# A change to a kernel

A Trainium2 kernel in Tile for eight cores. Each change is traced through the code before it is run; then its result is given, and at the end why.

## The inputs

From the reference program:

~~~python
kernel_name = 'mk_conv_attn_hybrid_d2_conv_nchw128_c48a10'
~~~

The reference program's inputs, by name, type and shape, before any split over the cores:

~~~text
x: bfloat16 [4, 128, 64, 64]
L0_conv_norm_w: bfloat16 [128]
L0_conv_norm_b: bfloat16 [128]
L0_conv_Wq: bfloat16 [128, 128]
L0_conv_bq: bfloat16 [128]
L0_conv_Wk: bfloat16 [128, 128]
L0_conv_bk: bfloat16 [128]
L0_conv_Wv: bfloat16 [128, 128]
L0_conv_bv: bfloat16 [128]
L0_conv_Wo: bfloat16 [128, 128]
L0_conv_bo: bfloat16 [128]
L1_attn_W_kv: bfloat16 [2048, 128]
L1_attn_q_proj: bfloat16 [8, 128]
L1_ffn_router_w: bfloat16 [128, 8]
L1_ffn_router_b: bfloat16 [8]
L1_ffn_expert_w: bfloat16 [8, 128, 128]
L1_ffn_expert_b: bfloat16 [8, 128]
~~~

## The kernel

This version passes the check below.

~~~python
import contextlib
import ml_dtypes
import numpy as np
import concourse.bass as bass
from concourse import mybir
ACT = mybir.ActivationFunctionType
OP = mybir.AluOpType
AX = mybir.AxisListType
BF = mybir.dt.bfloat16
F32 = mybir.dt.float32
U32 = mybir.dt.uint32
I32 = mybir.dt.int32
GROUPS = [list(range(8))]
C = 128
GROUP_UNITS = [[0, 1, 2], [3]]
BIG = 1.0e30
PB = 9
LIMIT = 3500.0
def input_shard_spec():
    return {"x": (("core_a", "core_b"), None, None, None)}
def const_tables():
    ident = np.eye(128, dtype=np.float32)
    gmat = np.kron(np.eye(32, dtype=np.float32), np.full((4, 4), 0.25, np.float32))
    hm = np.zeros((128, 8), np.float32)
    for j in range(4):
        for k in range(8):
            hm[32 * j + k, k] = 1.0
    first = np.ones((128, 128), np.float32)
    first[:, 0:96:12] = 0.0
    first[:, 96:128:4] = 0.0
    iota = np.tile(np.arange(8, dtype=np.float32), (128, 1))
    f = np.concatenate([ident, gmat, iota, first], axis=1)
    up = np.triu(np.ones((128, 128), np.float32))
    sel = np.zeros((128, 8, 128), np.float32)
    for e in range(8):
        sel[e, e, :] = 1.0
    b = np.concatenate([ident, up, 8.0 * up, np.full((128, 128), 8.0, np.float32), sel.reshape(128, 1024), hm], axis=1)
    pm = np.zeros((8, 128, 4, 8), np.float32)
    for p in range(8):
        for r in range(8):
            same = r // 2 == p // 2
            cur = same and p % 2 == 1 and r % 2 == 0
            pm[p, :, 0, r] = 1.0 if same else 0.0
            pm[p, :, 1, r] = 1.0 if cur else 0.0
            pm[p, :, 2, r] = 0.0 if same else -BIG
            pm[p, :, 3, r] = 0.0 if cur else -BIG
    return f, b.astype(ml_dtypes.bfloat16), pm.reshape(8 * 128, 32)
def kernel(tc, ins, outs):
    nc = tc.nc
    out = outs[0].rearrange("b c h w -> c b (h w)")
    x = ins["x"].rearrange("b c h w -> c (b h w)")
    ftab, btab, ptab = const_tables()
    ftab_d = nc.inline_tensor(ftab, name="ftab")
    btab_d = nc.inline_tensor(btab, name="btab")
    ptab_d = nc.inline_tensor(ptab, name="ptab")
    with (
        tc.tile_pool(name="const", bufs=1) as cp,
        tc.tile_pool(name="work", bufs=2) as wp,
        tc.tile_pool(name="psum", bufs=1, space=bass.MemoryType.PSUM) as pp,
    ):
        main = contextlib.ExitStack()
        main.enter_context(tc.block(schedule_with_timeline_sim=True))
        def ps_w(dt=F32):
            return pp.tile([128, 512], dt, name="w", tag="w", bufs=2)
        def ps_s():
            return pp.tile([128, 2, 512], F32, name="s", tag="s", bufs=2)
        def ps_o(k, dt=F32):
            return pp.tile([128, 512], dt, name="o%d" % k, tag="o%d" % k, bufs=1)
        xk = cp.tile([128, 4096], BF, name="xk")
        xq = cp.tile([128, 2048], BF, name="xq")
        for i in range(4):
            nc.sync.dma_start(xk[:, i * 1024:(i + 1) * 1024], x[:, i * 1024:(i + 1) * 1024])
        wq, wk, wv, wo = [cp.tile([128, 128], BF, name=n) for n in ("wq", "wk", "wv", "wo")]
        ft = cp.tile([128, 392], F32, name="ft")
        bt = cp.tile([128, 4 * 128 + 1024 + 8], BF, name="bt")
        nc.scalar.dma_start(bt[:, 0:128], btab_d[:, 0:128])
        for t, n in ((wq, "Wq"), (wk, "Wk"), (wv, "Wv"), (wo, "Wo")):
            nc.scalar.dma_start(t[:], ins["L0_conv_" + n][:, :])
        nc.scalar.dma_start(ft[:], ftab_d[:, :])
        idf, gmat, iota, first = ft[:, 0:128], ft[:, 128:256], ft[:, 256:264], ft[:, 264:392]
        idb, triu, tri8, ones8 = (bt[:, 128 * i:128 * i + 128] for i in range(4))
        sel = bt[:, 512:1536].rearrange("p (e f) -> p e f", e=8)
        hmask = bt[:, 1536:1544]
        vecs_b = cp.tile([128, 8], BF, name="vecs_b")
        cols = ("norm_w", "norm_b", "bq", "bv")
        for i, n in enumerate(cols):
            nc.sync.dma_start(vecs_b[:, i:i + 1], ins["L0_conv_" + n].rearrange("(p o) -> p o", o=1))
        bo_r = cp.tile([1, 128], BF, name="bo_r")
        nc.sync.dma_start(bo_r[:], ins["L0_conv_bo"].rearrange("(o p) -> o p", o=1))
        pid = nc.sync.partition_id()
        nc.sync.dma_start(xq[:, 0:512], x[:, bass.ds((pid % 2) * 1536, 512)])
        nc.sync.dma_start(bt[:, 128:1544], btab_d[:, 128:1544])
        nc.sync.dma_start(xq[:, 512:1536], x[:, bass.ds((pid % 2) * 1536 + 512, 1024)])
        nc.sync.dma_start(xq[:, 1536:2048], x[:, bass.ds((pid % 2) * 512 + 3072, 512)])
        pm = cp.tile([128, 4, 8], F32, name="pm")
        nc.sync.dma_start(pm[:].rearrange("p a b -> p (a b)"), ptab_d[bass.ds(pid * 128, 128), :])
        wkv = wp.tile([128, 8, 2, 128], BF, name="wkv", tag="ks", bufs=3)
        nc.sync.dma_start(wkv[:], ins["L1_attn_W_kv"].rearrange("(h d k) c -> d h k c", h=8, k=2))
        qp = cp.tile([8, 128], BF, name="qp")
        nc.sync.dma_start(qp[:], ins["L1_attn_q_proj"][:, :])
        rw_b = cp.tile([128, 8], BF, name="rw_b")
        nc.sync.dma_start(rw_b[:], ins["L1_ffn_router_w"][:, :])
        rb_b = cp.tile([128, 8], BF, name="rb_b")
        nc.sync.dma_start(rb_b[:], ins["L1_ffn_router_b"].rearrange("(o e) -> o e", o=1).broadcast_to([128, 8]))
        ew = cp.tile([128, 8, 128], BF, name="ew")
        nc.sync.dma_start(ew[:], ins["L1_ffn_expert_w"].rearrange("e d c -> d e c"))
        eb = cp.tile([8, 128], BF, name="eb")
        nc.sync.dma_start(eb[:], ins["L1_ffn_expert_b"][:, :])
        nhalf = cp.tile([128, 4], F32, name="nhalf")
        nc.vector.memset(nhalf[:], -0.5)
        ones1 = cp.tile([1, 128], BF, name="ones1")
        nc.vector.memset(ones1[:], 1.0)
        vecs = cp.tile([128, 8], F32, name="vecs")
        nc.vector.tensor_copy(vecs[:, 0:4], vecs_b[:, 0:4])
        nw, nb_ = vecs[:, 0:1], vecs[:, 1:2]
        zero = cp.tile([128, 640], BF, name="zero")
        nc.gpsimd.memset(zero[:], 0.0)
        def warm_up(n):
            wu = ps_s()
            for i in range(n):
                nc.tensor.matmul(wu[:, i % 2, :], lhsT=zero[:, 0:128], rhs=zero[:, 128:640], start=True, stop=True)
        warm_up(8)
        wT = cp.tile([128, 3, 128], BF, name="wT")
        tp = ps_w(BF)
        for i, w in enumerate((wq, wk, wv)):
            nc.tensor.transpose(tp[:, i * 128:(i + 1) * 128], w[:], idb)
        nc.scalar.copy(wT[:].rearrange("p a b -> p (a b)"), tp[:, 0:384])
        SC = 128.0 ** -0.5
        mp = ps_w()
        nc.tensor.matmul(mp[:, 0:128], lhsT=wT[:, 0, :], rhs=wT[:, 1, :], start=True, stop=True)
        nc.tensor.matmul(mp[:, 128:256], lhsT=wT[:, 2, :], rhs=wo[:], start=True, stop=True)
        msb = cp.tile([128, 128], F32, name="msb")
        wvo = cp.tile([128, 128], F32, name="wvo")
        nc.scalar.copy(msb[:], mp[:, 0:128])
        nc.scalar.copy(wvo[:], mp[:, 128:256])
        st = cp.tile([128, 8, 6], F32, name="st")
        for i in range(8):
            nc.vector.bn_stats(st[:, i, :], xk[:, i * 512:(i + 1) * 512])
        mv = cp.tile([128, 2], F32, name="mv")
        nc.vector.bn_aggr(mv[:], st[:].rearrange("p a b -> p (a b)"))
        m2 = cp.tile([128, 2], F32, name="m2")
        nc.vector.tensor_copy(m2[:, 0:1], mv[:, 0:1])
        nc.vector.scalar_tensor_tensor(out=m2[:, 1:2], in0=mv[:, 0:1], scalar=mv[:, 0:1], in1=mv[:, 1:2], op0=OP.mult, op1=OP.add)
        gps = ps_w()
        nc.tensor.matmul(gps[:, 0:2], lhsT=gmat, rhs=m2[:], start=True, stop=True)
        gs = cp.tile([128, 8], F32, name="gs")
        nc.vector.tensor_copy(gs[:, 0:2], gps[:, 0:2])
        nc.vector.tensor_tensor(out=gs[:, 2:3], in0=gs[:, 0:1], in1=gs[:, 0:1], op=OP.mult)
        nc.vector.scalar_tensor_tensor(out=gs[:, 3:4], in0=gs[:, 1:2], scalar=1e-5, in1=gs[:, 2:3], op0=OP.add, op1=OP.subtract)
        nc.gpsimd.tensor_tensor(out=gs[:, 4:5], in0=gs[:, 3:4], in1=nhalf[:, 0:1], op=OP.pow)
        av = cp.tile([128, 4], F32, name="av")
        nc.vector.tensor_tensor(out=av[:, 0:1], in0=gs[:, 4:5], in1=nw, op=OP.mult)
        nc.vector.tensor_tensor(out=av[:, 1:2], in0=gs[:, 0:1], in1=av[:, 0:1], op=OP.mult)
        nc.vector.tensor_tensor(out=av[:, 2:3], in0=nb_, in1=av[:, 1:2], op=OP.subtract)
        a_c, b_c = av[:, 0:1], av[:, 2:3]
        ga = cp.tile([128, 128], BF, name="ga")
        va = cp.tile([128, 128], BF, name="va")
        nc.vector.tensor_scalar(out=ga[:], in0=msb[:], scalar1=a_c, scalar2=SC, op0=OP.mult, op1=OP.mult)
        nc.vector.tensor_scalar(out=va[:], in0=wvo[:], scalar1=a_c, scalar2=None, op0=OP.mult)
        warm_up(8)
        qps = ps_w()
        nc.tensor.matmul(qps[:, 0:1], lhsT=wT[:, 1, :], rhs=vecs_b[:, 2:3], start=True, stop=False)
        nc.tensor.matmul(qps[:, 0:1], lhsT=msb[:], rhs=b_c, start=False, stop=True)
        qb = cp.tile([128, 1], F32, name="qb")
        nc.vector.tensor_scalar(out=qb[:], in0=qps[:, 0:1], scalar1=a_c, scalar2=SC, op0=OP.mult, op1=OP.mult)
        qt = cp.tile([128, 2048], BF, name="qt")
        def make_q(i):
            p = ps_w()
            nc.tensor.matmul(p[:], lhsT=ga[:], rhs=xq[:, i * 512:(i + 1) * 512], start=True, stop=True)
            nc.vector.tensor_scalar(out=qt[:, i * 512:(i + 1) * 512], in0=p[:], scalar1=a_c, scalar2=qb[:], op0=OP.mult, op1=OP.add)
        va_all = cp.tile([128, 32, 130], BF, name="va_all")
        nc.gpsimd.memset(va_all[:, :, 128:129], 1.0)
        def make_v(g):
            p = ps_w()
            for k in range(4):
                nc.tensor.matmul(p[:, k * 128:(k + 1) * 128], lhsT=xk[:, (4 * g + k) * 128:(4 * g + k + 1) * 128], rhs=va[:], start=True, stop=True)
            copy = nc.scalar.copy if g < 3 else nc.vector.tensor_copy
            copy(va_all[:, 4 * g:4 * g + 4, 0:128], p[:].rearrange("p (a b) -> p a b", a=4))
        onec = cp.tile([128, 1], BF, name="onec")
        nc.vector.memset(onec[:], 1.0)
        onem = cp.tile([128, 128], BF, name="onem")
        nc.vector.memset(onem[:], 1.0)
        kn = cp.tile([128, 1], F32, name="kn")
        unsafe = cp.tile([128, 4], F32, name="unsafe")
        sf0 = cp.tile([128, 1], F32, name="sf0")
        early = [True]
        def ps_g(k):
            return ps_o(k) if early[0] else ps_w()
        def key_norms():
            parts = []
            for i in range(8):
                sq = wp.tile([128, 2, 512], BF, name="sq", tag="p", bufs=PB)
                nc.scalar.activation(sq[:, 0, :], xk[:, i * 512:(i + 1) * 512], ACT.Square)
                parts.append(sq[:, 0, :])
            pk = ps_g(0)
            for i, part in enumerate(parts):
                for c in range(4):
                    q = 4 * i + c
                    nc.tensor.matmul(pk[:, q:q + 1], lhsT=part[:, c * 128:(c + 1) * 128], rhs=onec[:], start=True, stop=True)
            m = cp.tile([128, 1], F32, name="kmax")
            nc.vector.tensor_reduce(out=m[:], in_=pk[:, 0:32], axis=AX.X, op=OP.max)
            mb = cp.tile([128, 128], F32, name="kmaxb")
            nc.vector.tensor_copy(mb[:], m[:].broadcast_to([128, 128]))
            pr = ps_g(1)
            nc.tensor.matmul(pr[:, 0:128], lhsT=mb[:], rhs=idf, start=True, stop=True)
            nc.vector.tensor_reduce(out=kn[:], in_=pr[:, 0:128], axis=AX.X, op=OP.max)
        def guard(u):
            q = qt[:, u * 512:(u + 1) * 512]
            sq = wp.tile([128, 2, 512], BF, name="sq", tag="p", bufs=PB)
            nc.vector.tensor_tensor(out=sq[:, 0, :], in0=q, in1=q, op=OP.mult)
            pk = ps_g(0)
            nc.tensor.matmul(pk[:], lhsT=onem[:], rhs=sq[:, 0, :], start=True, stop=True)
            qn = wp.tile([128, 1], F32, name="qn")
            nc.vector.tensor_reduce(out=qn[:], in_=pk[:], axis=AX.X, op=OP.max)
            sf = sf0 if u == 0 else wp.tile([128, 1], F32, name="sf")
            nc.vector.tensor_scalar(out=sf[:], in0=qn[:], scalar1=kn[:], scalar2=LIMIT, op0=OP.mult, op1=OP.is_le)
            if u:
                nc.vector.tensor_scalar(out=q, in0=q, scalar1=sf[:], scalar2=None, op0=OP.mult)
            nc.vector.tensor_scalar(out=unsafe[:, u:u + 1], in0=sf[:], scalar1=-1.0, scalar2=1.0, op0=OP.mult, op1=OP.add)
        make_q(0)
        key_norms()
        guard(0)
        early[0] = False
        for g in range(3):
            make_v(g)
        crow = cp.tile([128, 128], F32, name="crow")
        def make_crow():
            bb = cp.tile([128, 128], F32, name="bb")
            nc.vector.tensor_copy(bb[:], b_c.broadcast_to([128, 128]))
            bvb = cp.tile([128, 128], BF, name="bvb")
            nc.vector.tensor_copy(bvb[:], vecs_b[:, 3:4].broadcast_to([128, 128]))
            cps = ps_w()
            nc.tensor.matmul(cps[:, 0:128], lhsT=bb[:], rhs=wvo[:], start=True, stop=False)
            nc.tensor.matmul(cps[:, 0:128], lhsT=bvb[:], rhs=wo[:], start=False, stop=False)
            nc.tensor.matmul(cps[:, 0:128], lhsT=ones1[:], rhs=bo_r[:], start=False, stop=True)
            nc.vector.tensor_copy(crow[:], cps[:, 0:128])
        t1 = cp.tile([128, 16, 128], F32, name="t1")
        def make_xt(i):
            p = ps_w(BF)
            for k in range(4):
                nc.tensor.transpose(p[:, k * 128:(k + 1) * 128], xq[:, (4 * i + k) * 128:(4 * i + k + 1) * 128], idb)
            nc.vector.tensor_tensor(
                out=t1[:, 4 * i:4 * i + 4, :], in0=p[:].rearrange("p (a b) -> p a b", a=4),
                in1=crow[:].unsqueeze(1).broadcast_to([128, 4, 128]), op=OP.add,
            )
        wkT = cp.tile([128, 8, 128], BF, name="wkT")
        wvT = cp.tile([128, 8, 128], BF, name="wvT")
        qsel = cp.tile([128, 4, 8, 32], BF, name="qsel")
        rbf = cp.tile([128, 8], F32, name="rbf")
        rwf = cp.tile([128, 8], F32, name="rwf")
        nc.gpsimd.memset(qsel[:], 0.0)
        def setup_rest():
            make_crow()
            yield
            for k in range(1, 4):
                make_q(k)
                yield
                guard(k)
                yield
            for k in range(4):
                make_xt(k)
                yield
            for kv, dst in ((0, wkT), (1, wvT)):
                for g in range(2):
                    p = ps_w(BF)
                    for k in range(4):
                        nc.tensor.transpose(p[:, k * 128:(k + 1) * 128], wkv[:, 4 * g + k, kv, :], idb)
                    nc.vector.tensor_scalar(out=dst[:, 4 * g:4 * g + 4, :].rearrange("p a b -> p (a b)"), in0=p[:], scalar1=0.5, scalar2=None, op0=OP.mult)
                    yield
            p = ps_w(BF)
            nc.tensor.transpose(p[:, 0:8], qp[:], idb[0:8, 0:8])
            for u in range(4):
                for i in range(2):
                    nc.vector.tensor_scalar(
                        out=qsel[:, u].rearrange("p (j i) m -> p j i m", i=2)[:, :, i, 2 * (u % 3) + i],
                        in0=p[:, 0:8].rearrange("p (j i) -> p j i", i=2)[:, :, i], scalar1=1.0, scalar2=None, op0=OP.mult,
                    )
            nc.gpsimd.tensor_copy(rbf[:], rb_b[:])
            nc.gpsimd.tensor_copy(rwf[:], rw_b[:])
        r0s = [cp.tile([128, 4, 4, 32], BF, name="r0_%d" % g) for g in range(2)]
        w0s = [cp.tile([128, 4 * len(us), 4, 32], BF, name="w0_%d" % g) for g, us in enumerate(GROUP_UNITS)]
        ptall = cp.tile([128, 16, 128], BF, name="ptall")
        mv2 = cp.tile([128, 16, 2], F32, name="mv2")
        ve2 = cp.tile([128, 16], F32, name="ve2")
        rs2 = cp.tile([128, 16], F32, name="rs2")
        t2bs = {}
        for t in r0s + w0s + [ptall]:
            nc.gpsimd.memset(t[:], 0.0)
        ssbs = [cp.tile([128, 512], F32, name="ssb%d" % g) for g in range(2)]
        ebase = cp.tile([128, 4], F32, name="ebase")
        nc.vector.memset(ebase[:], float(np.e))
        one1 = cp.tile([1, 1], F32, name="one1")
        nc.vector.memset(one1[:], 1.0)
        kss = {}
        vs = cp.tile([128, 16, 1024], BF, name="vs")
        zT1 = cp.tile([128, 4, 512], BF, name="zT1")
        def ln_stats(t, tag):
            s6 = wp.tile([128, 4, 6], F32, name="s6" + tag)
            mvt = wp.tile([128, 4, 2], F32, name="mv" + tag)
            for c in range(4):
                nc.vector.bn_stats(s6[:, c, :], t[:, c, :])
            for c in range(4):
                nc.vector.bn_aggr(mvt[:, c, :], s6[:, c, :])
            ve = wp.tile([128, 4], F32, name="ve" + tag)
            nc.vector.tensor_scalar(out=ve[:], in0=mvt[:, :, 1], scalar1=1e-5, scalar2=None, op0=OP.add)
            rs = wp.tile([128, 4], F32, name="rs" + tag)
            nc.gpsimd.tensor_tensor(out=rs[:], in0=ve[:], in1=nhalf[:], op=OP.pow)
            return mvt, rs
        def ln_apply(t, z, mvt, rs):
            for c in range(4):
                nc.vector.tensor_scalar(
                    out=z[:, c, :], in0=t[:, c, :], scalar1=mvt[:, c, 0:1], scalar2=rs[:, c:c + 1], op0=OP.subtract, op1=OP.mult,
                )
        def bcast_all(dst, src):
            with tc.collective(replica_groups=GROUPS, shared_outs=[dst], sems=1) as cc:
                (rv,) = cc.sems
                cc.remote_dma_broadcast_einops(dst, src, remote_sem=rv, repeat="R p f -> S p R f")
                cc.wait_inc(rv, 16, acquire=[dst])
        def front(item, p):
            kind, u, idx = item
            if kind == "k":
                nc.tensor.matmul(p, lhsT=wkT[:, idx, :], rhs=zT1[:, u, :], start=True, stop=True)
            else:
                c, g = idx // 2, idx % 2
                nc.tensor.matmul(p, lhsT=zT1[:, u, c * 128:(c + 1) * 128], rhs=wvT[:, 4 * g:4 * g + 4, :].rearrange("p a b -> p (a b)"), start=True, stop=True)
        def back(item, p):
            kind, u, idx = item
            th = wp.tile([128, 512], F32, name="th", tag="th", bufs=2)
            nc.scalar.activation(th[:], p, ACT.Tanh)
            if kind == "k":
                dst = kss[u][:, idx, :]
            else:
                dst = vs[:, 4 * u + idx // 2, (idx % 2) * 512:(idx % 2) * 512 + 512]
            nc.vector.scalar_tensor_tensor(out=dst, in0=th[:], scalar=1.0, in1=p, op0=OP.add, op1=OP.mult)
        oacc = {}
        def post1(u):
            t = t1[:, 4 * u:4 * u + 4]
            for a in range(2):
                o = oacc.pop((u, a))[:].rearrange("p (b f) -> p b f", b=2)
                rinv = wp.tile([128, 2], F32, name="rinv")
                nc.vector.reciprocal(out=rinv[:], in_=o[:, :, 128])
                for b in range(2):
                    c = 2 * a + b
                    nc.vector.scalar_tensor_tensor(
                        out=t[:, c, :], in0=o[:, b, 0:128], scalar=rinv[:, b:b + 1], in1=t[:, c, :], op0=OP.mult, op1=OP.add,
                    )
            yield
            mv1, rs1 = ln_stats(t, "a")
            yield
            yield
            z = wp.tile([128, 4, 128], BF, name="z1")
            ln_apply(t, z, mv1, rs1)
            yield
            pz = ps_w(BF) if u < 3 else ps_o(1, BF)
            for c in range(4):
                nc.tensor.transpose(pz[:, c * 128:(c + 1) * 128], z[:, c, :], idb)
            nc.vector.tensor_copy(zT1[:, u, :], pz[:])
            yield
            kss[u] = wp.tile([128, 8, 512], BF, name="ks", tag="ks", bufs=3)
            if u == 3:
                hold[0] = True
                yield from wide(3, "k")
                hold[0] = False
                scores(3, ps_w())
                yield
                yield from wide(3, "v")
                return
            items = [("k", u, h) for h in range(8)] + [("v", u, q) for q in range(8 if u < 2 else 0)]
            prev = None
            sc = 0
            for it in items + [None]:
                p = None
                if it is not None:
                    p = ps_w()
                    front(it, p[:])
                if prev is not None:
                    back(prev[0], prev[1][:])
                prev = (it, p)
                sc += 1
                if sc == (11 if u < 2 else 9):
                    scores(u, ps_w())
                yield
            if u == 2:
                while not staged[0]:
                    yield
                yield from wide(2, "v")
        hold, staged, vdone = [False], [False], set()
        def wide(u, kind):
            prev = None
            for k in (0, 2, 4, 6, None):
                p = None
                if k is not None:
                    p = ps_s()
                    for d in range(2):
                        front((kind, u, k + d), p[:, d, :])
                if prev is not None:
                    if kind == "k":
                        dst = kss[u][:, prev[0]:prev[0] + 2, :].rearrange("p a b -> p (a b)")
                    else:
                        dst = vs[:, 4 * u + prev[0] // 2, :]
                    nc.scalar.activation(dst, prev[1][:].rearrange("p a b -> p (a b)"), ACT.Silu, scale=2.0)
                prev = (k, p)
                if k is None and kind == "v":
                    vdone.add(u)
                if kind == "v" or k == 6:
                    yield
        def scores(u, sp):
            g = u // 3
            ssb = ssbs[g]
            for ii in range(2):
                for j in range(4):
                    nc.tensor.matmul(
                        sp[32 * j:32 * j + 32, :], lhsT=qsel[:, u, 2 * j + ii, :], rhs=kss[u][:, 2 * j + ii, :],
                        start=ii == 0, stop=ii == 1, tile_position=(0, 32 * j),
                    )
            if u % 3 == 0:
                nc.vector.tensor_copy(ssb[:], sp[:])
            else:
                nc.vector.tensor_tensor(out=ssb[:], in0=sp[:], in1=ssb[:], op=OP.add)
            if u == GROUP_UNITS[g][-1]:
                mloc = wp.tile([128, 1], F32, name="mloc")
                nc.vector.tensor_reduce(out=mloc[:], in_=ssb[:], axis=AX.X, op=OP.max)
                mall = wp.tile([128, 8, 1], F32, name="mall")
                bcast_all(mall[:], mloc[:])
                maxes[g] = (mloc, mall)
        maxes, ready = {}, {}
        flag = cp.tile([1, 1], F32, name="flag")
        flag_i = cp.tile([1, 1], I32, name="flag_i")
        run = {}
        def heads(g):
            units = GROUP_UNITS[g]
            nu = len(units)
            nch = 4 * nu
            w = 8 * nch
            r0, w0, ssb = r0s[g], w0s[g], ssbs[g]
            mloc, mall = maxes[g]
            mm = wp.tile([128, 2, 8], F32, name="mm")
            nc.vector.tensor_tensor(out=mm[:], in0=pm[:, 2:4, :], in1=mall[:].rearrange("p r o -> p o r").broadcast_to([128, 2, 8]), op=OP.add)
            mx = wp.tile([128, 2], F32, name="mx")
            nc.vector.tensor_reduce(out=mx[:], in_=mm[:], axis=AX.X, op=OP.max)
            px = ps_w()
            nc.tensor.transpose(px[0:1, 0:128], mloc[:], idf)
            nc.tensor.transpose(px[0:1, 128:256], mx[:, 0:1], idf)
            nc.tensor.transpose(px[0:1, 256:384], mx[:, 1:2], idf)
            row = wp.tile([1, 384], F32, name="row")
            nc.vector.tensor_copy(row[:], px[0:1, 0:384])
            yield
            mp = wp.tile([1, 4, 16, 2], F32, name="mp")
            nc.vector.memset(mp[:], 0.0)
            own, same, pre = (row[:, 128 * k:128 * k + 128].rearrange("p (j u i) -> p j u i", j=4, i=2) for k in range(3))
            nc.vector.tensor_reduce(out=mp[:, :, 0, :], in_=pre[:, :, 0:nu, :].rearrange("p j u i -> p j i u"), axis=AX.X, op=OP.max)
            if g == 0:
                mtot = cp.tile([1, 4, 2], F32, name="mtot")
                nc.vector.tensor_reduce(out=mtot[:], in_=same[:, :, 0:nu, :].rearrange("p j u i -> p j i u"), axis=AX.X, op=OP.max)
                run["m"] = mtot
            else:
                nc.vector.tensor_tensor(out=mp[:, :, 0, :], in0=mp[:, :, 0, :], in1=run["m"][:], op=OP.max)
            for u in range(1, nu):
                nc.vector.tensor_tensor(out=mp[:, :, u, :], in0=mp[:, :, u - 1, :], in1=own[:, :, u - 1, :], op=OP.max)
            py = ps_w()
            nc.tensor.matmul(py[:, 0:1], lhsT=mp[:].rearrange("p j u i -> p (j u i)"), rhs=one1[:], start=True, stop=True)
            mprev = wp.tile([128, 1], F32, name="mprev")
            nc.vector.tensor_copy(mprev[:], py[:, 0:1])
            yield
            mcum = wp.tile([128, 512], F32, name="mcum", tag="f", bufs=4)
            nc.vector.tensor_tensor_scan(out=mcum[:], data0=ssb[:], data1=ssb[:], initial=mprev[:], op0=OP.max, op1=OP.max)
            df = wp.tile([128, 512], F32, name="df", tag="f", bufs=4)
            nc.vector.tensor_tensor(out=df[:], in0=ssb[:], in1=mcum[:], op=OP.subtract)
            yield
            e = cp.tile([128, 512], BF, name="e%d" % g)
            nc.scalar.activation(e[:], df[:], ACT.Exp)
            yield
            pe = ps_w(BF)
            for c in range(4):
                nc.tensor.transpose(pe[:, c * 128:(c + 1) * 128], e[:, c * 128:(c + 1) * 128], idb)
            eT = cp.tile([128, 8, nu, 4], BF, name="eT%d" % g)
            for u in range(nu):
                nc.vector.tensor_copy(
                    eT[:].rearrange("p (j i) u c -> p u c j i", i=2)[:, u],
                    pe[:].rearrange("p (c j k) -> p c j k", c=4, j=4)[:, :, :, 2 * u:2 * u + 2],
                )
            eTf = eT[:].rearrange("p h u c -> p (h u c)")
            yield
            def prefix(src, row, tag):
                inc = wp.tile([128, 8, nch], F32, name="inc" + tag, tag="inc")
                tot = cp.tile([128, 8, nch], F32, name="tot%s%d" % (tag, g))
                tf = tot[:].rearrange("p h c -> p (h c)")
                flat = inc[:].rearrange("p h c -> p (h c)")
                nc.vector.tensor_copy(tf, src)
                nc.vector.tensor_tensor_scan(out=flat, data0=first[:, 96 * g:96 * g + w], data1=tf, initial=0.0, op0=OP.mult, op1=OP.add)
                msg = wp.tile([128, 9], F32, name="msg", tag="msg")
                nc.vector.tensor_copy(msg[:, 0:8], inc[:, :, nch - 1])
                nc.vector.tensor_reduce(out=msg[:, 8:9], in_=unsafe[:], axis=AX.X, op=OP.add)
                ball = wp.tile([128, 8, 9], F32, name="ball" + tag)
                bcast_all(ball[:], msg[:])
                if g == 1 and tag == "u":
                    nc.vector.tensor_reduce(out=flag[:, 0:1], in_=ball[0:1, :, 8], axis=AX.X, op=OP.add)
                    nc.vector.tensor_copy(flag_i[:], flag[:, 0:1])
                nc.vector.tensor_tensor(out=tf, in0=flat, in1=tf, op=OP.subtract)
                return tot, ball
            def pred(ball, tag):
                o = wp.tile([128, 2, 8], F32, name="pred" + tag)
                for row in ((0, 1) if g == 0 else (1,)):
                    tmp = wp.tile([128, 8, 8], F32, name="wtmp", tag="wtmp")
                    nc.vector.tensor_tensor(out=tmp[:], in0=ball[:, :, 0:8], in1=pm[:, row, :].unsqueeze(2).broadcast_to([128, 8, 8]), op=OP.mult)
                    nc.vector.tensor_reduce(out=o[:, row], in_=tmp[:].rearrange("p r f -> p f r"), axis=AX.X, op=OP.add)
                if g == 0:
                    keep = cp.tile([128, 8], F32, name="keep" + tag)
                    nc.vector.tensor_copy(keep[:], o[:, 0])
                    run[tag] = keep
                else:
                    nc.vector.tensor_tensor(out=o[:, 1], in0=o[:, 1], in1=run[tag][:], op=OP.add)
                return o[:, 1]
            pu = ps_w()
            nc.tensor.matmul(pu[:, 128:128 + w], lhsT=ones8, rhs=eTf, start=True, stop=True)
            nc.tensor.matmul(pu[:, 0:w], lhsT=tri8, rhs=eTf, start=True, stop=True)
            exu, ballu = prefix(pu[:, 128:128 + w], 0, "u")
            uf = wp.tile([128, 8, nch], F32, name="uf", tag="uf")
            nc.vector.tensor_tensor(out=uf[:].rearrange("p h c -> p (h c)"), in0=pu[:, 0:w], in1=exu[:].rearrange("p h c -> p (h c)"), op=OP.add)
            yield
            while g + 2 not in vdone:
                yield
            pW = ps_w()
            for c in range(nch):
                for h in range(8):
                    q = h * nch + c
                    nc.tensor.matmul(pW[:, q:q + 1], lhsT=vs[:, 12 * g + c, h * 128:(h + 1) * 128], rhs=eTf[:, q:q + 1], start=True, stop=True)
            exw, ballw = prefix(pW[:, 0:w], 1, "w")
            yield
            up = pred(ballu, "u")
            nc.vector.tensor_tensor(out=uf[:], in0=uf[:], in1=up.unsqueeze(2).broadcast_to([128, 8, nch]), op=OP.add)
            rf = wp.tile([128, 8, nu, 4], F32, name="rf", tag="rf")
            nc.vector.reciprocal(out=rf[:].rearrange("p h u c -> p (h u c)"), in_=uf[:].rearrange("p h c -> p (h c)"))
            for u in range(nu):
                nc.vector.tensor_scalar(
                    out=r0[:, :, :, 2 * u:2 * u + 2], in0=rf[:].rearrange("p (j i) u c -> p u c j i", i=2)[:, u],
                    scalar1=1.0, scalar2=None, op0=OP.mult,
                )
            yield
            pr = ps_w(BF)
            for c in range(4):
                nc.tensor.transpose(pr[:, c * 128:(c + 1) * 128], r0[:, c].rearrange("p j k -> p (j k)"), idb)
            rsum = cp.tile([128, 512], BF, name="rsum%d" % g)
            nc.vector.tensor_copy(rsum[:], pr[:])
            yield
            wpv = pred(ballw, "w")
            nc.vector.tensor_tensor(out=exw[:], in0=exw[:], in1=wpv.unsqueeze(2).broadcast_to([128, 8, nch]), op=OP.add)
            for u in range(nu):
                nc.vector.tensor_copy(
                    w0[:, 4 * u:4 * u + 4, :, 2 * u:2 * u + 2],
                    exw[:].rearrange("p (j i) (u c) -> p u c j i", i=2, u=nu)[:, u],
                )
            yield
            wT_ = cp.tile([128, nch, 128], BF, name="wT_%d" % g)
            for u in range(nu):
                pw = ps_w(BF)
                for c in range(4):
                    nc.tensor.transpose(pw[:, c * 128:(c + 1) * 128], w0[:, 4 * u + c].rearrange("p j k -> p (j k)"), idb)
                nc.vector.tensor_copy(wT_[:, 4 * u:4 * u + 4, :].rearrange("p a b -> p (a b)"), pw[:])
                yield
            ready[g] = (e, rsum, wT_)
        def warm(dst, n=1):
            for _ in range(n):
                nc.tensor.matmul(dst, lhsT=zero[:, 0:128], rhs=zero[:, 128:128 + dst.shape[-1]], start=False, stop=False, skip_group_check=True)
        def attn(units):
            e, rsum, wT_ = ready[units[0] // 3]
            items = [(u, c, j) for u in units for c in (0, 2) for j in (0, 2)]
            pos, rbds, pend = {}, {}, []
            def masks(u):
                rbd = wp.tile([128, 2, 512], BF, name="rbd")
                for k in range(2):
                    q = 2 * (u % 3) + k
                    nc.vector.tensor_scalar(out=rbd[:, k], in0=rsum[:], scalar1=hmask[:, q:q + 1], scalar2=None, op0=OP.mult)
                rbds[u] = rbd
            def outer(n, u, c, j):
                rbd = rbds[u]
                pa = ps_s()
                for k in range(2):
                    for d in range(2):
                        r = slice(32 * (j + d), 32 * (j + d) + 32)
                        nc.tensor.matmul(
                            pa[:, d, k * 256:(k + 1) * 256].rearrange("p (i t) -> p i t", i=2), lhsT=e[r, (c + k) * 128:(c + k + 1) * 128],
                            rhs=rbd[r, :, (c + k) * 128:(c + k + 1) * 128], start=True, stop=True, tile_position=(32 * (j + d), 0),
                        )
                am = wp.tile([128, 2, 4, 128], BF, name="am", tag="p", bufs=PB)
                amr = wp.tile([128, 2, 2, 256], BF, name="amr", tag="p", bufs=PB)
                nc.scalar.copy(amr[:].rearrange("p d k f -> p (d k f)"), pa[:].rearrange("p a b -> p (a b)"))
                src = amr[:].rearrange("p d k (i t) -> p (d k i) t", i=2)
                nc.vector.tensor_tensor(
                    out=am[:].rearrange("p a b t -> p (a b) t"), in0=src, in1=triu.unsqueeze(1).broadcast_to([128, 8, 128]), op=OP.mult,
                )
                pend.append((u, c, j, am))
            def weigh():
                u, c0, j, am = pend.pop(0)
                if c0 == 0 and j == 0:
                    pos[u] = ps_o(0)
                po = pos[u]
                for k in range(2):
                    c = c0 + k
                    oc = po[:, c * 128:(c + 1) * 128]
                    if j == 0:
                        nc.tensor.matmul(oc, lhsT=rsum[:, c * 128:(c + 1) * 128], rhs=wT_[:, 4 * (u % 3) + c, :], start=c == 0, stop=False, skip_group_check=True)
                    for h in range(4):
                        nc.tensor.matmul(oc, lhsT=am[:, h // 2, 2 * k + h % 2, :], rhs=vs[:, 4 * u + c, (2 * j + h) * 128:(2 * j + h + 1) * 128], start=False, stop=j == 2 and h == 3, skip_group_check=True)
                if c0 == 2 and j == 2:
                    t = t1[:, 4 * u:4 * u + 4]
                    nc.vector.tensor_tensor(out=t, in0=po[:].rearrange("p (c f) -> p c f", c=4), in1=t, op=OP.add)
                    t2b = wp.tile([128, 4, 128], BF, name="t2b", bufs=4)
                    nc.gpsimd.tensor_copy(t2b[:].rearrange("p a b -> p (a b)"), t.rearrange("p a b -> p (a b)"))
                    t2bs[u] = t2b
                    s6 = wp.tile([128, 4, 6], F32, name="s6b")
                    for c in range(4):
                        nc.vector.bn_stats(s6[:, c, :], t[:, c, :])
                    for c in range(4):
                        nc.vector.bn_aggr(mv2[:, 4 * u + c, :], s6[:, c, :])
                    nc.vector.tensor_scalar(out=ve2[:, 4 * u:4 * u + 4], in0=mv2[:, 4 * u:4 * u + 4, 1], scalar1=1e-5, scalar2=None, op0=OP.add)
                    nc.gpsimd.tensor_tensor(out=rs2[:, 4 * u:4 * u + 4], in0=ve2[:, 4 * u:4 * u + 4], in1=nhalf[:], op=OP.pow)
                    active.append(prep(u))
            masks(units[0])
            yield
            for n, it in enumerate(items):
                while hold[0]:
                    yield
                outer(n, *it)
                if it[1:] == (0, 2) and it[0] != units[-1]:
                    masks(it[0] + 1)
                if len(pend) > 2:
                    weigh()
                yield
            while pend:
                weigh()
                yield
        zTs, pTs = {}, {}
        def prep(u):
            yield
            z = wp.tile([128, 4, 128], F32, name="z2", tag="f", bufs=4)
            nb2 = wp.tile([128, 4], F32, name="nb2")
            nc.vector.scalar_tensor_tensor(out=nb2[:], in0=mv2[:, 4 * u:4 * u + 4, 0], scalar=-1.0, in1=rs2[:, 4 * u:4 * u + 4], op0=OP.mult, op1=OP.mult)
            for c in range(4):
                q = 4 * u + c
                if c != 1:
                    nc.scalar.activation(z[:, c, :], t1[:, q, :], ACT.Identity, scale=rs2[:, q:q + 1], bias=nb2[:, c:c + 1])
                else:
                    nc.vector.tensor_scalar(out=z[:, c, :], in0=t1[:, q, :], scalar1=mv2[:, q, 0:1], scalar2=rs2[:, q:q + 1], op0=OP.subtract, op1=OP.mult)
            yield
            pz = ps_w()
            for c in range(4):
                nc.tensor.transpose(pz[:, c * 128:(c + 1) * 128], z[:, c, :], idf)
            zTf = wp.tile([128, 512], F32, name="zTf", tag="f", bufs=4)
            nc.scalar.copy(zTf[:], pz[:])
            zT = wp.tile([128, 512], BF, name="z2T", bufs=4)
            nc.vector.tensor_copy(zT[:], zTf[:])
            zTs[u] = zT
            yield
            pl = ps_w()
            for c in range(4):
                nc.tensor.matmul(pl[:, c * 8:(c + 1) * 8], lhsT=zTf[:, c * 128:(c + 1) * 128], rhs=rwf[:], start=True, stop=True)
            lg = wp.tile([128, 4, 8], F32, name="lg")
            nc.vector.tensor_tensor(out=lg[:], in0=pl[:, 0:32].rearrange("p (c e) -> p c e", c=4), in1=rbf[:].unsqueeze(1).broadcast_to([128, 4, 8]), op=OP.add)
            mx = wp.tile([128, 4, 8], F32, name="mx8")
            ix = wp.tile([128, 4, 8], U32, name="ix8")
            for c in range(4):
                nc.vector.max(out=mx[:, c, :], in_=lg[:, c, :])
            d = wp.tile([128, 4], F32, name="d12")
            nc.vector.tensor_tensor(out=d[:], in0=mx[:, :, 1], in1=mx[:, :, 0], op=OP.subtract)
            ed = wp.tile([128, 4], F32, name="ed")
            nc.gpsimd.tensor_tensor(out=ed[:], in0=ebase[:], in1=d[:], op=OP.pow)
            for c in range(4):
                nc.vector.max_index(out=ix[:, c, :], in_max=mx[:, c, :], in_values=lg[:, c, :])
            ixf = wp.tile([128, 4, 2], F32, name="ixf")
            nc.vector.tensor_copy(ixf[:], ix[:, :, 0:2])
            oh = wp.tile([128, 2, 4, 8], F32, name="oh")
            for k in range(2):
                nc.vector.tensor_tensor(out=oh[:, k], in0=iota.unsqueeze(1).broadcast_to([128, 4, 8]), in1=ixf[:, :, k:k + 1].broadcast_to([128, 4, 8]), op=OP.is_equal)
            yield
            g = wp.tile([128, 4, 2], F32, name="g12")
            sd = wp.tile([128, 4], F32, name="sd")
            nc.vector.tensor_scalar(out=sd[:], in0=ed[:], scalar1=1.0, scalar2=None, op0=OP.add)
            nc.vector.reciprocal(out=g[:, :, 0], in_=sd[:])
            nc.vector.tensor_tensor(out=g[:, :, 1], in0=g[:, :, 0], in1=ed[:], op=OP.mult)
            for k in range(2):
                nc.vector.tensor_tensor(out=oh[:, k], in0=oh[:, k], in1=g[:, :, k:k + 1].broadcast_to([128, 4, 8]), op=OP.mult)
            nc.vector.tensor_tensor(out=ptall[:, 4 * u:4 * u + 4, 0:8], in0=oh[:, 0], in1=oh[:, 1], op=OP.add)
            yield
            pq = ps_w(BF)
            for c in range(4):
                nc.tensor.transpose(pq[:, c * 128:(c + 1) * 128], ptall[:, 4 * u + c, :], idb)
            pT = wp.tile([128, 512], BF, name="pT")
            nc.scalar.copy(pT[:], pq[:])
            pTs[u] = pT
        def experts():
            pend, pfs = [], {}
            def begin(u):
                pf = ps_o(1)
                pfs[u] = pf
                nc.tensor.matmul(pf[:], lhsT=eb[:], rhs=pTs[u][0:8, :], start=True, stop=False)
                for c in range(4):
                    nc.tensor.matmul(pf[:, c * 128:(c + 1) * 128], lhsT=t2bs[u][:, c, :], rhs=idb, start=False, stop=False)
            def gate(n, u, e_):
                pb = ps_s()
                for k in range(2):
                    nc.tensor.matmul(pb[:, k, :], lhsT=sel[:, e_ + k, :], rhs=pTs[u][:], start=True, stop=True)
                xe = wp.tile([128, 2, 512], BF, name="xe", tag="p", bufs=PB)
                src = pb
                if n % 4:
                    src = wp.tile([128, 2, 512], BF, name="gb", tag="p", bufs=PB)
                    nc.scalar.copy(src[:].rearrange("p a b -> p (a b)"), pb[:].rearrange("p a b -> p (a b)"))
                nc.vector.tensor_tensor(out=xe[:], in0=src[:], in1=zTs[u][:].unsqueeze(1).broadcast_to([128, 2, 512]), op=OP.mult)
                pend.append((u, e_, xe))
            def expert():
                u, e_, xe = pend.pop(0)
                if e_ == 0:
                    begin(u)
                pf = pfs[u]
                for k in range(2):
                    nc.tensor.matmul(pf[:], lhsT=ew[:, e_ + k, :], rhs=xe[:, k, :], start=False, stop=e_ + k == 7)
                if e_ == 6:
                    ob = wp.tile([128, 512], BF, name="ob")
                    nc.scalar.copy(ob[:], pf[:])
                    oall = wp.tile([128, 8, 512], BF, name="oall", tag="ks", bufs=3)
                    bcast_all(oall[:], ob[:])
                    for r in range(8):
                        t0 = (r % 2) * 1536 + u * 512 if u < 3 else 3072 + (r % 2) * 512
                        nc.sync.dma_start(out[:, r // 2, t0:t0 + 512], oall[:, r, :])
            n = 0
            for u in range(4):
                while u not in pTs:
                    if pend:
                        expert()
                    yield
                for e_ in range(0, 8, 2):
                    while hold[0]:
                        yield
                    gate(n, u, e_)
                    n += 1
                    if len(pend) > 2:
                        expert()
                    yield
            while pend:
                expert()
                yield
        s_tiles, av_queue, active, fast = {}, [], [], [True]
        def emit_s(t):
            if t < 64:
                u, g = t // 16, t % 16
                s = ps_s()
                for k in range(2):
                    kt = 2 * g + k
                    nc.tensor.matmul(s[:, k, :], lhsT=xk[:, kt * 128:(kt + 1) * 128], rhs=qt[:, u * 512:(u + 1) * 512], start=True, stop=True)
                s_tiles[t] = s
        def emit_exp(t):
            p = wp.tile([128, 2, 512], BF, name="p", tag="p", bufs=PB)
            scale = sf0[:] if fast[0] and t < 16 else 1.0
            nc.scalar.activation(p[:].rearrange("p a b -> p (a b)"), s_tiles.pop(t)[:].rearrange("p a b -> p (a b)"), ACT.Exp, scale=scale)
            av_queue.append((t, p))
        def emit_av():
            t, p = av_queue.pop(0)
            u, g = t // 16, t % 16
            for c in range(4):
                if g == 0 and c % 2 == 0:
                    oacc[(u, c // 2)] = ps_o(c // 2)
                o = oacc[(u, c // 2)]
                for k in range(2):
                    kt = 2 * g + k
                    nc.tensor.matmul(
                        o[:, (c % 2) * 256:(c % 2) * 256 + 129], lhsT=p[:, k, c * 128:(c + 1) * 128], rhs=va_all[:, kt, 0:129],
                        start=kt == 0 and c % 2 == 0, stop=kt == 31, skip_group_check=True,
                    )
            if g == 15:
                active.append(post1(u))
                advance()
        def advance():
            for g in list(active):
                if next(g, "done") == "done":
                    active.remove(g)
        def drain():
            while active:
                advance()
        def group(g):
            while g not in maxes:
                yield
            yield
            yield
            yield from heads(g)
        def stream():
            for g in range(2):
                while g not in ready:
                    yield
                yield from attn(GROUP_UNITS[g])
        emit_s(0)
        active.append(setup_rest())
        active.append(group(0))
        for t in range(64):
            emit_s(t + 1)
            emit_exp(t)
            lag = 6 if t < 8 else 4 if t < 10 else 2
            if 3 <= t + 3 < 8:
                make_v(t + 3)
            while len(av_queue) > (lag if t < 63 else 0):
                emit_av()
            if t >= 8:
                advance()
            if 52 <= t < 63:
                advance()
        staged[0] = True
        active.insert(0, active.pop())
        active.append(group(1))
        prio = set(active)
        att = stream()
        active.append(att)
        active.append(experts())
        while active:
            for g in list(active):
                for _ in range(2 if g in prio or g is att else 1):
                    if g in active and next(g, "done") == "done":
                        active.remove(g)
        main.close()
        def slow_stage1(u):
            make_q(u)
            make_xt(u)
            nm = wp.tile([2, 512], BF, name="nm")
            pn = ps_w()
            for c in range(4):
                m8 = wp.tile([128, 8], F32, name="m8")
                for i in range(8):
                    p = ps_s()
                    nc.tensor.matmul(p[:, 0, :], lhsT=qt[:, u * 512 + c * 128:u * 512 + (c + 1) * 128], rhs=xk[:, i * 512:(i + 1) * 512], start=True, stop=True)
                    nc.vector.tensor_reduce(out=m8[:, i:i + 1], in_=p[:, 0, :], axis=AX.X, op=OP.max)
                hl = wp.tile([128, 3], F32, name="hl")
                nc.vector.tensor_reduce(out=hl[:, 2:3], in_=m8[:], axis=AX.X, op=OP.max)
                nc.vector.tensor_scalar(out=hl[:, 2:3], in0=hl[:, 2:3], scalar1=-1.0, scalar2=None, op0=OP.mult)
                hb = wp.tile([128, 1], BF, name="hb")
                nc.vector.tensor_copy(hb[:], hl[:, 2:3])
                nc.vector.tensor_copy(hl[:, 0:1], hb[:])
                nc.vector.tensor_tensor(out=hl[:, 1:2], in0=hl[:, 2:3], in1=hl[:, 0:1], op=OP.subtract)
                nc.tensor.transpose(pn[0:2, c * 128:(c + 1) * 128], hl[:, 0:2], idf)
            nc.vector.tensor_copy(nm[:], pn[0:2, :])
            for t in range(16 * u, 16 * u + 16):
                s = ps_s()
                for k in range(2):
                    kt = 2 * (t % 16) + k
                    nc.tensor.matmul(s[:, k, :], lhsT=xk[:, kt * 128:(kt + 1) * 128], rhs=qt[:, u * 512:(u + 1) * 512], start=True, stop=False)
                    nc.tensor.matmul(s[:, k, :], lhsT=ones2[:], rhs=nm[:], start=False, stop=True)
                s_tiles[t] = s
                emit_exp(t)
                emit_av()
        ones2 = cp.tile([2, 128], BF, name="ones2")
        nc.vector.memset(ones2[:], 1.0)
        vdone.clear()
        fast[0] = False
        for state in (ready, maxes, pTs, zTs, t2bs, kss, run):
            state.clear()
        redo = nc.values_load(flag_i[0:1, 0:1], min_val=0, max_val=32)
        with tc.If(redo > 0):
            for u in range(4):
                slow_stage1(u)
                drain()
                if u >= 2:
                    for _ in heads(u - 2):
                        pass
            for units in GROUP_UNITS:
                for _ in attn(units):
                    pass
                drain()
            for _ in experts():
                pass
~~~

## The check

Each version is built for the chip and then run in the instruction-level simulator with its race detector on. The run must end, and the outputs must be finite and agree with the reference within bounds. A version can fail by a data race, a semaphore race, a deadlock, NaN or inf, wrong values, a read of memory that it has not written, or a refusal by the build. The simulator fills memory that was never written with NaN and refuses most reads of bytes that still belong to an earlier tile. Tile gives a tile its slot at its first write; tiles of one tag take their slots in the order in which the code first writes them, while other ready work may be reordered; a deadlock over slots is found when the kernel is built.

## Change 1, to the kernel above

~~~diff
--- before.py
+++ after.py
@@ -384,6 +384,7 @@
                 while not staged[0]:
                     yield
                 yield from wide(2, "v")
+        prio = set()
         hold, staged, vdone = [False], [False], set()
         def wide(u, kind):
             prev = None
@@ -615,7 +616,9 @@
                         nc.vector.bn_aggr(mv2[:, 4 * u + c, :], s6[:, c, :])
                     nc.vector.tensor_scalar(out=ve2[:, 4 * u:4 * u + 4], in0=mv2[:, 4 * u:4 * u + 4, 1], scalar1=1e-5, scalar2=None, op0=OP.add)
                     nc.gpsimd.tensor_tensor(out=rs2[:, 4 * u:4 * u + 4], in0=ve2[:, 4 * u:4 * u + 4], in1=nhalf[:], op=OP.pow)
-                    active.append(prep(u))
+                    p = prep(u)
+                    active.insert(0, p)
+                    prio.add(p)
             masks(units[0])
             yield
             for n, it in enumerate(items):
@@ -805,7 +808,7 @@
         staged[0] = True
         active.insert(0, active.pop())
         active.append(group(1))
-        prio = set(active)
+        prio.update(active)
         att = stream()
         active.append(att)
         active.append(experts())
~~~

### Trace

1. The diff, hunk by hunk.
 - Hunk 1: `prio = set()` is created before `hold`; a Python set, no memory.
 - Hunk 2: in `weigh()`, `active.append(prep(u))` becomes `active.insert(0, p)` plus `prio.add(p)`. It moves the emission order of the prep tiles, among them those of tags `f` (4 slots), `nb2`, `w` (PSUM, 2), `z2T` (4), `lg`, `oh`, `pT`, and of the `ptall` columns.
 - Hunk 3: `prio = set(active)` becomes `prio.update(active)`. Same name, no buffer.

2. Names. `weigh` is nested in `kernel`, and `prio` is bound there before any call. `p` inside `weigh` is local, and no later line of `weigh` uses it otherwise. No operand, shape or engine changes, and no wait is removed. What remains is order.

3. Fast path, the final `while active` loop. It walks `list(active)`, so a prep inserted during an `att` step starts in the next round, first, with two steps. prep has five yields, so six `next` calls finish it: three rounds. `att` also takes two steps a round, and a unit has 4 items, so p1 arrives about two rounds after p0. By then p0 has made four calls (through the `pl` block). In the following round p1 takes its first two calls and then p0 its last two, including `pT`. So pT_0 is written before pT_1, and likewise pT_1 before pT_2.

4. Do tags `f` or `w` run short in the fast path? prep holds one `f` tile across a yield (`z2`, then `zTf`). Two live preps plus `df` of heads(1) make three, and one extra inside a step makes four. The `w` tiles of prep are written and read within one step. No tile there waits for a reader emitted behind a full tag. `experts` holds at `while u not in pTs`, so Python order is respected as well.

5. Slow path, under `tc.If(redo > 0)`. It is built whatever the flag's value. `active` is empty after each `drain()`. Then `for units in GROUP_UNITS: for _ in attn(units): pass` runs attn([0,1,2]) to the end with no `advance()`. The inserts give [p0], then [p1, p0], then [p2, p1, p0]. Before the change the list was [p0, p1, p2].

6. `drain()` calls `advance()`, one `next` each in list order. Call 2: z2 of units 2, 1, 0, three `f` slots. Call 3: zTf of unit 2 takes the fourth slot; zTf of unit 1 takes the slot of z2 of unit 2, whose transposes are already emitted. `f` closes. `z2T` and `t2b` have `bufs=4`, enough for all four units.

7. Call 6: `pT = wp.tile([128, 512], BF, name="pT")`. It has no `bufs`, and pool `work` has `bufs=2`, so tag pT has two slots. First writes are now in the order pT_2, pT_1, pT_0, then pT_3 after attn([3]). The readers are `begin` and `gate`, all in `experts()`, emitted last.

8. Does the old order already overfill the tag? There the order is pT_0, pT_1, pT_2. pT_2 needs the readers of pT_0: experts of unit 0, which come first in `experts()` and use tags `s`, `p`, `o1`, not `w`. attn([3]) before them also needs no `w` tile. The scheduler may run them ahead of the pT_2 copy, so two slots suffice.

9. The new order: pT_2 and pT_1 fill both slots, and the copy into pT_0 waits for one of them to be released. Could units 1 or 2 be gated early? `gate` writes `pb = ps_s()`, tag `s`, through `lhsT=sel[...], rhs=pTs[u][:]`. The first such tile in `experts()` is unit 0's, and its first write reads pT_0. Tiles of one tag are first written in code order, so no `pb` of unit 1 or 2 can precede it. `begin` likewise writes `pf = ps_o(1)`, tag `o1` with one slot, unit 0 first.

10. The cycle: pT_0's slot waits for the readers of pT_1 or pT_2; those wait in tag order behind unit 0's `pb`; that `pb` waits for pT_0. Reordering other ready work cannot cut it, because each edge is a data dependence, a held slot or the tag order.

11. Weighing: the fast path closes in steps 3 and 4, and no race or unwritten read appears. The slot cycle in the fallback branch holds on every schedule and meets the build before any simulation. The forecast is a deadlock over the two `pT` slots.

Verdict before the run: it deadlocks (chance of passing: 6 in 100).

### Result

The version deadlocked.

~~~text
concourse.bass_interp.DeadlockException: Deadlock detected!
Tile pT_5701 (needed by I-5702, InstTensorCopy from kernel.py::692) is waiting for a slot of tag 'pT' (without tag= or offset=, a tile's tag is its name) of pool 'work' (bufs=2); all of that tag's slots are held by pT_5687, pT_5694.
If the tiles on a line above must be live at the same time, raise bufs= for their tag or give some of them another tag.
Core 0, ins I-5849, InstTensorCopy from kernel.py::692 deadlocked waiting for instruction I-5702, InstTensorCopy from kernel.py::692 to start in instruction I-5849
Core 0, ins I-5851, InstMatmult from kernel.py::705 deadlocked waiting for instruction I-5702, InstTensorCopy from kernel.py::692 to complete in instruction I-5851
Core 0, ins I-5852, InstMatmult from kernel.py::705 deadlocked waiting for instruction I-5702, InstTensorCopy from kernel.py::692 to complete in instruction I-5852
Core 0, ins I-5852, InstMatmult from kernel.py::705 deadlocked waiting for instruction I-5851, InstMatmult from kernel.py::705 to start in instruction I-5852
Core 0, ins I-5854, InstTensorTensor from kernel.py::711 deadlocked waiting for instruction I-5851, InstMatmult from kernel.py::705 to complete in instruction I-5854
Core 0, ins I-5854, InstTensorTensor from kernel.py::711 deadlocked waiting for instruction I-5852, InstMatmult from kernel.py::705 to complete in instruction I-5854
Core 0, ins I-5856, InstMatmult from kernel.py::705 deadlocked waiting for instruction I-5851, InstMatmult from kernel.py::705 to start in instruction I-5856
Core 0, ins I-5857, InstMatmult from kernel.py::705 deadlocked waiting for instruc
~~~

## Trying a fix

Steps 5 to 10 found it: `pT_5701` is unit 0's, and `pT_5687` and `pT_5694`, written first by `drain()`, hold both slots (`bufs=2`). The fallback must insert its preps in unit order; `fast[0]` tells the paths apart and costs no memory, unlike more slots.

~~~diff
--- before.py
+++ after.py
@@ -618,5 +618,5 @@
                     nc.gpsimd.tensor_tensor(out=rs2[:, 4 * u:4 * u + 4], in0=ve2[:, 4 * u:4 * u + 4], in1=nhalf[:], op=OP.pow)
                     p = prep(u)
-                    active.insert(0, p)
+                    active.insert(0 if fast[0] else len(active), p)
                     prio.add(p)
             masks(units[0])
~~~

`fast[0]` is already False when the fallback is traced, so its list becomes [p0, p1, p2] again and the `pT` tiles are written in unit order, as in the passing kernel. The fast path keeps the front insertion and double steps. No tile is added. The remaining risk is a slot cycle or race in the fast path's new order; the two-round spacing between preps argues against one. Chance of passing: 92 in 100.

The patched version passed the check.

The pass confirms that the fallback's reversed order was the fault and that the fast path builds and runs with front insertion; the patched version was not run on a chip. The patch cures the fault and adds no wait. It gives up front insertion in the fallback, where `prio.add(p)` has no effect. Calling `advance()` while the fallback walks `attn(units)` is another place to mend, untested.

## Why change 1 failed

The rule is Tile's: tiles of one tag are first written in the order in which the code writes them, and a slot is free only once its holder's readers are done. Here, with two slots for three held tiles and the later gates behind unit 0's in tag order, the tile read first must be among the first two written. Before the change `active.append(prep(u))` gave that, because unit 0 was written first, in the order in which `experts()` reads.

On a chip. The build stops while the instructions are being ordered, so no program exists and nothing reaches a chip.

The trace in hindsight. The cause matches the message and the pass. Steps 5 to 10 decided it: the reversed list in `drain()`, the two `pT` slots, and tag `s` holding later gates behind unit 0's. Step 8 rightly explains the old order for pT_2, though it does not follow pT_3. The patched version supports steps 3 and 4, since it keeps the new order in the fast path, and step 8, since it restores the old order in the fallback with two slots. It does not test the reversed order of step 6.

To carry over. When a change reorders generators that each write a tile of a shared tag, compare the new write order with the order of the readers, in every branch that is built. With fewer slots than tiles held until later readers, and with the holders' readers waiting (as here in tag order) behind those of the first tile read, that first tile must not be the one left without a slot.
